# A change to a kernel

A Trainium2 kernel in raw Bass. Each change is traced through the code before it is run; then its result is given, and at the end why.

## The inputs

The reference program's inputs, by name, type and shape:

~~~text
L0_attn_x: float32 [2, 1024, 128]
L0_attn_w_down_q: float32 [64, 128]
L0_attn_w_down_kv: float32 [64, 128]
L0_attn_w_up_q: float32 [1024, 64]
L0_attn_w_up_k: float32 [1024, 64]
L0_attn_w_up_v: float32 [1024, 64]
L0_attn_w_out: float32 [128, 1024]
L0_attn_ln_scale: float32 [128]
L0_attn_ln_bias: float32 [128]
L0_ffn_gate_w: float32 [128, 8]
L0_ffn_gate_b: float32 [8]
L0_ffn_w1: float32 [8, 128, 512]
L0_ffn_b1: float32 [8, 512]
L0_ffn_w2: float32 [8, 512, 128]
L0_ffn_b2: float32 [8, 128]
L0_c: float32 [2, 128]
L0_wmod: float32 [128, 768]
~~~

## The kernel

This version passes the check below. Parts that the changes do not touch are left out, as marked.

~~~python
from contextlib import ExitStack
import numpy as np
import concourse.bass as bass
from concourse import mybir
ALU = mybir.AluOpType
ACT = mybir.ActivationFunctionType
AX = mybir.AxisListType
F32 = mybir.dt.float32
F32R = mybir.dt.float32r
I32 = mybir.dt.int32
P = 128
B, S, D = 2, 1024, 128
# ... lines 13 to 15 left out
HP = H // 2
NPAIR = B * HP
HALF = 512
NSTEP = 2 * TB
NGRP = NSTEP // 2
NMAX = 2 * TB
# ... lines 22 to 39 left out
def build(nc, t, out):
    ctx = ExitStack()
    with ctx:
# ... lines 43 to 70 left out
        at = [0]
        def part(size):
# ... lines 73 to 77 left out
        tmp = part(HALF)
# ... lines 79 to 88 left out
        hi_of, lo_of = (q_hi, k_hi), (q_lo, k_lo)
        one_row = sb("one_row", [P, P], F32R)
        neg_row = sb("neg_row", [P, 2, S], F32R)
        probs = sb("probs", [P, 4, 2, HALF])
# ... lines 93 to 111 left out
        g_tmp, g_abs = [probs[:, 2 + n, 0, :].rearrange("p (b m d) -> p b m d", b=B, m=2) for n in range(2)]
# ... lines 113 to 149 left out
        ps_s = pb("ps_s", (P, 4, HALF))
        ps_m = pb("ps_m", (P, 2, HALF))
        ps_o = pb("ps_o")
        ps_x = pb("ps_x")
        signals = {
            "cond_exp": "exp(-c) is there (scalar)",
            "cond_wide": "silu(c) as equal columns (vector)",
            "mod_product": "a part of the modulations is in PSUM (tensor)",
            "mod_copied": "and in SBUF (scalar)",
            "mod_scales": "1 is added to the scales (vector)",
            "gates": "the gates are kept away from zero (vector)",
            "residual": "a batch's x has its gated first block input (gpsimd)",
            "g_product": "half of the folded output weights is in PSUM (tensor)",
            "g_copied": "and in SBUF (scalar)",
            "g_gated": "one batch's, times its gate (gpsimd)",
            "var_ready": "variances of a batch's tokens, before the attention (vector)",
            "dev_ready": "their roots (scalar)",
            "inv_ready": "the inverse roots of batch 1's and its shifts (vector)",
            "norm0": "batch 0's x is normalised (vector)",
            "norm1": "batch 1's x is normalised (scalar)",
            "modulated": "a step of batch 1's modulation (gpsimd)",
            "tile_norm": "a tile's second normalisation, batch 0 (vector)",
            "tile_norm_1": "the same for batch 1 (scalar)",
            "features_T": "four tiles transposed (tensor)",
            "features": "and scaled and biased in SBUF (scalar)",
            "latent_product": "a part of the latents (tensor)",
            "latent_hi": "its upper bits (scalar)",
            "latent_lo": "its lower bits (batch 0: vector, batch 1: gpsimd)",
            "latent_copied": "batch 1: the whole of it is in SBUF (scalar)",
            "value_product": "a batch's latents with tokens on partitions (tensor)",
            "values": "and in SBUF (scalar)",
            "constants": "vector's constants",
            "tables": "gpsimd's constants",
            "pool_step": "gpsimd's steps that read each other",
            "vector_step": "vector's steps that read each other",
            "weights_split": "a step of the split of a pair's up projections (gpsimd)",
# ... lines 186 to 194 stand in the diff
            "pool_upper": "pair 1: its upper bits (scalar)",
            "pool_lower": "pair 1: its lower bits (gpsimd)",
            "max_product": "both heads' scores of 128 queries for the maxima (tensor)",
            "max_reduced": "their rows' maxima (vector)",
            "max_row": "both heads' maxima of half the queries, negated (vector)",
            "scores": "both heads' scores of a step, less the maximum (tensor)",
            "probs": "their probabilities (scalar)",
            "sums": "values times a step's probabilities, both heads (tensor)",
            "added": "a step is in the sums of probabilities (gpsimd)",
            "den_product": "a pair's denominators; half of the last pair's (tensor)",
            "den_read": "and read (scalar)",
            "den_columns": "half of the last pair's, queries on partitions (tensor)",
            "inverses": "denominators inverted (vector)",
            "sums_copied": "latent sums of half a pair are in SBUF (scalar)",
            "divided": "and divided (vector)",
            "out_product": "half a pair's share of the output (tensor)",
            "out_added": "and added to x (vector)",
            "var2_ready": "variances of batch 0's sums, then of batch 1's by halves (vector)",
            "inv2_step": "a step of batch 0's inverse roots (gpsimd)",
            "inv2_ready": "the inverse roots, batch 0's with their shifts (gpsimd)",
# ... lines 215 to 217 left out
            "norm2_T": "half of it transposed (tensor)",
            "norm2_features": "and in SBUF (scalar)",
            "logit_product": "a batch's logits (tensor)",
            "logits": "biased, less their maximum (vector)",
            "logit_exp": "their exponentials (scalar)",
            "counts": "running counts of the experts' tokens (vector)",
            "counts_before": "summed over partitions (tensor)",
            "weighted": "a batch's tokens times their score (vector)",
            "slots": "first a batch's slots, then its tiles' experts (vector)",
            "slots_T": "a tile of slots transposed (tensor)",
            "slots_in": "and in SBUF (scalar)",
            "hidden_product": "a tile's hidden layer (tensor)",
            "hidden": "with bias and relu (scalar)",
            "y_product": "a tile's outputs (tensor)",
            "y_copied": "and in SBUF (scalar, from tile T_DVE on vector with b2)",
            "finished": "times the gate, plus the tokens' x (vector)",
            "token_ids": "the tokens of a group's slots (vector)",
# ... lines 235 to 250 left out
        LAST = NPAIR - 1
        def n_step(p, st):
            return NSTEP * p + st + 1
# ... lines 254 to 266 left out
        def n_unit(q, u):
            return 4 * (q == 1) + u + 1 if q < 2 else 4 * (q - 1) + u + 1
        def n_up(q, u):
            return n_unit(q, u) + (4 if q >= 2 else 0)
        def uppers(q, n):
            return (s["pool_upper"], n - 4) if q == 1 else (s["upper"], n)
        def lowers(q):
            return (s["pool_lower"], 4) if q == 1 else (s["lower"], all_units(q))
        def all_units(q):
            return n_unit(q, 3)
# ... lines 277 to 281 left out
        def units_of_max(q, n):
            qt, kh = max_tile(n)
            return n_unit(q, max(UNITS.index((0, qt // 4)), UNITS.index((1, kh))))
# ... lines 285 to 289 left out
        T_BANK = [ps_s[:, 0, :], ps_s[:, 1, :], ps_m[:, 0, :], ps_m[:, 1, :]]
        C_BANK = [ps_s[:, 2, :], ps_s[:, 3, :], ps_s[:, 0, :], ps_s[:, 1, :],
                  ps_m[:, 0, :], ps_m[:, 1, :], ps_o[:], ps_x[:]]
        V_BANK = [ps_m[:, 0, :], ps_m[:, 0, :]]
# ... lines 294 to 299 stand in the diff
        count_bank = [ps_x[:], ps_m[:, 1, :]]
        def max_banks(q, n):
            return ps_s[:, 2 * (n % 2):2 * (n % 2) + 2, :] if q == 0 else ps_m[:]
        @block.tensor
        def _(pe):
            pe.wait_ge(s["cond_wide"], 1)
            pe.wait_ge(wmod_in, 16)
            for b in range(B):
                for n in range(2):
                    nc.tensor.matmul(ps_s[:, 2 * b + n, 0:3 * D], c_rep[:, b, :], wmod_sb[:, n * 3 * D:(n + 1) * 3 * D],
                                     start=True, stop=True).then_inc(s["mod_product"], 1)
            def folded():
                pe.wait_ge(vo_in, 32)
                for n, bank in enumerate((ps_m[:, 1, :], ps_o[:])):
# ... lines 314 to 335 left out
            def up(q, u):
                w, c = unit_columns(q, u)
                if u == 0:
                    pe.wait_ge(s["weights_split"], 2 * (q + 1))
                if q == 0 and u == 0:
                    pe.wait_ge(s["latent_lo"], 4)
                if q == 0 and u == 2:
                    pe.wait_ge(s["values"], 1)
                    pe.wait_ge(s["g_copied"], 2)
                if q == 1:
                    pe.wait_ge(s["lower"], n_unit(0, u))
# ... lines 347 to 353 stand in the diff
                src = (cq, ck)[w][:, b * S + c.start:b * S + c.stop]
                for twin, bank in enumerate(unit_banks(q, u)[0:2 if q < 2 else 1]):
                    for n, m in enumerate((wh, wl)):
                        ins = nc.tensor.matmul(bank, m[:, q % 2, w, twin, :], src, start=(n == 0), stop=(n == 1))
                ins.then_inc(s["up_product"], 1)
            def maxima(q, n):
                qt, kh = max_tile(n)
                pe.wait_ge(*uppers(q, units_of_max(q, n)))
                if q == 0 and n < 2:
                    pe.wait_ge(s["up_copied"], n + 1)
                ge(pe, s["max_reduced"], n - 1 if q == 0 else NMAX * q + n)
                bank = max_banks(q, n)
                for h in range(2):
# ... lines 367 to 373 stand in the diff
                ge(pe, s["probs"], n_step(p, st) - 2)
                if kt == 0:
                    pe.wait_ge(row_placed[half], 128 * (p + 1))
                if p > 0 and st == (5 if p == LAST else 3):
                    pe.wait_ge(s["den_read"], n_den(p - 1))
                if 0 < p < LAST and st in (11, 15):
                    pe.wait_ge(s["out_added"], n_part(p - 1, st == 15))
                if p == LAST and st == 13:
                    pe.wait_ge(s["out_added"], n_part(p - 1, 0))
                kc, qc = slice(kt * P, (kt + 1) * P), slice(half * HALF, (half + 1) * HALF)
# ... lines 384 to 393 stand in the diff
            def pv(p, st):
                half, kt = divmod(st, TB)
                pe.wait_ge(s["probs"], n_step(p, st))
                if kt == 0:
                    ge(pe, s["sums_copied"], 2 * p + half)
                for h in range(2):
                    ins = nc.tensor.matmul(ps_o[64 * h:64 * h + 64, :], c_all[:, (p // HP) * TB + kt, :], probs[:, st % 4, h, :],
                                           start=(kt == 0), stop=(kt == TB - 1))
                ins.then_inc(s["sums"], 1)
            def denominators(p, bank):
                for half in range(2):
                    wait_adds(pe, p, TB * half + TB - 1)
                    for h in range(2):
                        ins = nc.tensor.matmul(bank[quarter(2 * half + h), :], ones[:, 0:32], acc[:, buf(p, half), h, :],
                                               start=True, stop=True)
                ins.then_inc(s["den_product"], 1)
            def den_steps(st):
                half, kt = divmod(st, TB)
                for n in range(2):
                    for h in range(2):
                        ins = nc.tensor.matmul(ps_m[quarter(2 * h + n), half, :], ones[:, 0:32], probs[:, (st + n) % 4, h, :],
                                               start=(kt == 0), stop=(kt == TB - 2))
                if kt == TB - 2:
                    ins.then_inc(s["den_product"], 1)
            def den_columns(half):
                pe.wait_ge(s["den_read"], n_den(LAST, half))
                ge(pe, s["out_added"], n_part(LAST, 0) if half else 0)
                for n in range(4):
                    ins = nc.tensor.matmul(ps_m[:, 0, 2 * n:2 * n + 2], den[:, n * P:(n + 1) * P], head_row[:],
                                           start=True, stop=True)
                ins.then_inc(s["den_columns"], 1)
            def last_outputs(half):
                pe.wait_ge(s["sums_copied"], n_part(LAST, half))
                if half == 0:
                    pe.wait_ge(s["inverses"], n_den(LAST, 0))
                pe.wait_ge(s["out_added"], n_part(LAST, half) - 1)
                for n in range(4):
                    for h in range(2):
                        ins = nc.tensor.matmul(last_banks[half][h][:, n * P:(n + 1) * P],
                                               ou[rows(h), buf(LAST, half), n * P:(n + 1) * P],
                                               g_all[rows(h), LAST // HP, LAST % HP, :], start=True, stop=True)
                ins.then_inc(s["out_product"], 1)
            def outputs(p, half, bank):
                pe.wait_ge(s["divided"], n_part(p, half))
                if p % HP == 0 and half == 0:
                    pe.wait_ge(s["g_gated"], p // HP + 1)
                for n in range(4):
                    ins = nc.tensor.matmul(bank[:, n * P:(n + 1) * P], ou[:, buf(p, half), n * P:(n + 1) * P],
                                           g_all[:, p // HP, p % HP, :], start=True, stop=True)
                ins.then_inc(s["out_product"], 1)
# ... lines 444 to 451 left out
            up(0, 0)
            up(0, 1)
            values(0)
            folded()
            up(0, 2)
            up(0, 3)
            up(1, 0)
            up(1, 1)
            for n in range(NMAX):
                maxima(0, n)
                if n == 1:
                    up(1, 2)
                    up(1, 3)
# ... lines 465 to 475 left out
            def h2_features(b, g):
                pe.wait_ge(s["norm2"], g + 2 if b else 1)
                bank = ps_m[:, g, :] if b else ps_x[:]
                if b == 0:
                    pe.wait_ge(*lowers(LAST))
                    ge(pe, s["norm2_features"], g)
                elif g == 0:
                    pe.wait_ge(s["inverses"], n_den(LAST, 1))
                for n in range(4):
                    ins = nc.tensor.transpose(bank[:, n * P:(n + 1) * P], h2[:, TB * b + 4 * g + n, :], ident[:])
                ins.then_inc(s["norm2_T"], 1)
            def logits(b, halves):
                pe.wait_ge(s["norm2_features"], 2 * b + halves[-1] + 1)
                for n in range(4 * halves[0], 4 * halves[-1] + 4):
                    ins = nc.tensor.matmul(logit_bank[b][:, n * E:(n + 1) * E], h2T[:, n * P:(n + 1) * P], gw_sb[:],
                                           start=True, stop=True)
                if halves[-1]:
                    ins.then_inc(s["logit_product"], 1)
            def counts_before(b):
                pe.wait_ge(s["counts"], b + 1)
# ... lines 496 to 548 stand in the diff
            pv(LAST, NSTEP - 1)
            den_columns(1)
            def slots_T(i, k):
                g = k // GS
                if k == NA * GS:
                    pe.wait_ge(tile_in, 16)
                elif k % GS == 0 or k == NA * GS + 1:
                    pe.wait_ge(group_in[g % NR], 16 * (g // NR + 1))
                ge(pe, s["slots_in"], k)
                nc.tensor.transpose(ps_s[:, 2, 0:P], xs[g % NR][:, k % GS, 0:D], ident[:]).then_inc(s["slots_T"], 1)
            expert = {}
            def up_e(i, k):
# ... lines 561 to 567 left out
                for c in range(4):
                    ins = nc.tensor.matmul(ps_s[:, i % 2, c * P:(c + 1) * P], w1_sb[i][:, c * P:(c + 1) * P], xT[i % 2],
# ... lines 570 to 582 left out
            last_outputs(1)
            for k in range(NG * GS):
                up_e(k % NI, k)
                if k == T_LOG[1]:
                    logits(1, (1,))
# ... lines 588 to 594 left out
                if k in T_FEAT:
                    h2_features(1, T_FEAT.index(k))
                if k == T_LOG[0]:
                    logits(1, (0,))
                if k == T_CN:
                    counts_before(1)
            down_e((NG * GS - 1) % NI, NG * GS - 1)
        @block.scalar
        def _(act):
# ... lines 604 to 610 left out
            for n in range(4):
                act.wait_ge(s["mod_product"], n + 1)
                dst = mod[:, n // 2, 3 * (n % 2):3 * (n % 2) + 3, :].rearrange("p a d -> p (a d)")
                nc.scalar.copy(dst, ps_s[:, n, 0:3 * D]).then_inc(s["mod_copied"], 1)
# ... lines 615 to 623 left out
            def folded_out():
                for n, bank in enumerate((ps_m[:, 1, :], ps_o[:])):
                    act.wait_ge(s["g_product"], n + 1)
                    nc.scalar.copy(g_raw[:, n * HALF:(n + 1) * HALF], bank).then_inc(s["g_copied"], 1)
# ... lines 628 to 633 left out
            def latent_upper(n):
# ... lines 635 to 637 left out
                nc.scalar.copy((cq, ck)[w][:, c:c + HALF], C_BANK[n]).then_inc(s["latent_hi"], 1)
                if n >= 4:
                    nc.scalar.copy(latent_raw[n - 4], C_BANK[n][64:128, :]).then_inc(s["latent_copied"], 1)
            def values_out(b):
                act.wait_ge(s["value_product"], b + 1)
                nc.scalar.copy(c_all[:, TB * b:TB * b + TB, :].rearrange("p a l -> p (a l)"), V_BANK[b]).then_inc(s["values"], 1)
            def upper(q, u):
                w, c = unit_columns(q, u)
# ... lines 646 to 655 stand in the diff
            def expo(p, st):
                act.wait_ge(s["scores"], n_step(p, st))
                n = n_step(p, st) - 4
                if n > 0:
                    act.wait_ge(s["sums"], n)
                    if n <= NSTEP * LAST:
                        wait_adds(act, *divmod(n - 1, NSTEP))
                nc.scalar.activation(probs[:, st % 4, :, :], ps_s[:, 2 * (st % 2):2 * (st % 2) + 2, :], ACT.Exp,
                                     scale=SCALE).then_inc(s["probs"], 1)
            def o_out(p, half):
                act.wait_ge(s["sums"], NSTEP * p + TB * half + TB)
                ge(act, s["out_product"], n_part(p, half) - (2 if half else 4))
                nc.scalar.copy(ou[:, buf(p, half), :], ps_o[:]).then_inc(s["sums_copied"], 1)
            def den_out(p, bank, half=0):
                act.wait_ge(s["den_product"], n_den(p, half))
                ge(act, den_cols_in, 64 * p)
                ge(act, s["den_columns"], half)
                nc.scalar.copy(den[:], bank).then_inc(s["den_read"], 1)
# ... lines 674 to 677 left out
            def up_copy(u):
                act.wait_ge(s["up_product"], n_unit(1, u))
                straight, swapped = unit_banks(1, u)
                nc.scalar.copy(turn_a[u], straight)
                nc.scalar.copy(turn_b[u], swapped).then_inc(s["up_copied"], 1)
            def upper_1(u):
                w, c = unit_columns(1, u)
                act.wait_ge(s["pool_rotated"], u + 1)
                nc.scalar.copy(hi_of[w][:, 1, c], turn_a[u]).then_inc(s["pool_upper"], 1)
# ... lines 687 to 690 left out
            upper(0, 0)
            upper(0, 1)
            up_copy(0)
            upper(0, 2)
            up_copy(1)
            upper(0, 3)
# ... lines 697 to 715 left out
            def h2T_out(b, g):
                act.wait_ge(s["norm2_T"], 2 * b + g + 1)
                to = h2T[:, g * HALF:(g + 1) * HALF]
                if b and g:
                    act.wait_ge(mod_col_in, 32)
                    ins = nc.scalar.activation(to, ps_m[:, g, :], ACT.Identity, bias=mod_col[:, 0:1], scale=mod_col[:, 1:2])
                else:
                    ins = nc.scalar.copy(to, ps_m[:, g, :] if b else ps_x[:])
                ins.then_inc(s["norm2_features"], 1)
# ... lines 725 to 754 stand in the diff
                act.wait_ge(s["hidden_product"], k + 1)
                ge(act, s["y_product"], k - 1)
                for c in range(4):
                    ins = nc.scalar.activation(hid[i % 2][:, c * P:(c + 1) * P], ps_s[:, i % 2, c * P:(c + 1) * P], ACT.Relu,
                                               bias=b1_sb[i][:, c:c + 1])
                ins.then_inc(s["hidden"], 1)
            def slots_out(i, k):
                act.wait_ge(s["slots_T"], k + 1)
                ge(act, s["hidden_product"], k - 1)
                nc.scalar.copy(xT[i % 2], ps_s[:, 2, 0:P]).then_inc(s["slots_in"], 1)
            def y_out(i, k):
                act.wait_ge(s["y_product"], k + 1)
                nc.scalar.copy(ys[k % NY], Y_BANK[k % 3][:, 0:D]).then_inc(s["y_copied"], 1)
            slots_out(0, 0)
            for k in range(NA * GS):
# ... lines 770 to 776 left out
                if k == T_LOG[1]:
                    exp_logits(1)
# ... lines 779 to 784 left out
        def _(pool):
# ... lines 786 to 825 left out
            def residual(b, step):
# ... lines 827 to 830 left out
                else:
                    pool.wait_ge(s["residual"], 2 * b + 1)
                    V.tensor_tensor(x_sb[:, tb, :], x_sb[:, tb, :], h0[:, tb, :], ALU.add).then_inc(s["residual"], 1)
            def modulate(step):
# ... lines 835 to 840 left out
                V.tensor_tensor(hb, hb, wide(1, 1 - step), (ALU.mult, ALU.add)[step]).then_inc(s["modulated"], 1)
# ... lines 842 to 851 left out
            def turn_1(u):
# ... lines 853 to 860 left out
                V.tensor_tensor(a, a, b, ALU.add).then_inc(s["pool_rotated"], 1)
# ... lines 862 to 874 left out
            def add(p, st):
                half, kt = divmod(st, TB)
                pool.wait_ge(s["probs"], n_step(p, st))
                if kt == 1:
                    first = probs[:, (st - 1) % 4, :, :]
                    ge(pool, s["den_product"], n_den(p + half - 2))
                else:
                    first = acc[:, buf(p, half), :, :]
                    pool.wait_ge(s["added"], n_add(p, st) - 1)
                V.tensor_tensor(acc[:, buf(p, half), :, :], first, probs[:, st % 4, :, :], ALU.add).then_inc(s["added"], 1)
# ... lines 885 to 895 left out
            def modulate_2(step):
# ... lines 897 to 901 left out
                V.tensor_tensor(hb, hb, wide(0, 4 - step), (ALU.mult, ALU.add)[step]).then_inc(s[("norm2_scaled", "norm2")[step]], 1)
# ... lines 903 to 913 left out
            for p in range(LAST):
                for st in range(NSTEP):
# ... lines 916 to 923 left out
                    if st == 0 and 1 <= p <= 4:
                        pool.wait_ge(s["added"], n_add(p - 1, NSTEP - 1))
# ... lines 926 to 931 left out
            def place(k):
# ... lines 933 to 945 left out
        def _(dve):
# ... lines 947 to 976 left out
            def normalise(dst, src, tiles):
                for k in tiles:
                    ins = V.tensor_scalar(dst[:, k, :], src[:, k, :], mv[:, k, 0:1], sd[:, 0, k:k + 1],
                                          ALU.subtract, ALU.mult)
                    if dst is hn:
# ... lines 982 to 999 left out
            mod_now = lambda m: ps_s[:, 0:1, m * D:(m + 1) * D].to_broadcast([P, TB, D])
            then(V.scalar_tensor_tensor(out=hb, in0=mod_now(1), scalar=1.0, in1=hb, op0=ALU.add, op1=ALU.mult))
            then(V.tensor_tensor(hb, hb, mod_now(0), ALU.add))
# ... lines 1003 to 1013 left out
            def turn(q, u):
                w, c = unit_columns(q, u)
                straight, swapped = unit_banks(q, u)
                n = n_unit(q, u)
                dve.wait_ge(s["up_product"], n_up(q, u))
                V.tensor_tensor(straight, straight, cos_sb[:, c], ALU.mult).then_inc(s["turned"], 1)
                part = tmp[:, 0:c.stop - c.start]
                ge(dve, s["rotated"], n - 1)
                V.tensor_tensor(part, swapped, sin_sb[:, c], ALU.mult).then_inc(s["turned"], 1)
                dve.wait_ge(s["turned"], 2 * n)
                V.tensor_tensor(straight, straight, part, ALU.add).then_inc(s["rotated"], 1)
            def turn_cos(q, u):
                straight, swapped = unit_banks(q, u)
                dve.wait_ge(s["swapped"], n_swap(q, u))
                V.tensor_tensor(straight, straight, cos_sb[:, unit_columns(q, u)[1]], ALU.mult).then_inc(s["turned"], 1)
            def turn_sin(q, u):
                straight, swapped = unit_banks(q, u)
                V.tensor_tensor(swapped, swapped, sin_sb[:, unit_columns(q, u)[1]], ALU.mult).then_inc(s["turned"], 1)
            def turn_sum(q, u):
# ... lines 1033 to 1043 stand in the diff
                dve.wait_ge(s["max_product"], NMAX * q + n + 1)
                ge(dve, s["max_row"], 2 * q + n // TB - 1)
                V.reduce_max(mx[:, :, kh, qt], max_banks(q, n), AX.X).then_inc(s["max_reduced"], 1)
            def neg_max(q, half):
                dve.wait_ge(s["max_reduced"], NMAX * q + TB * (half + 1))
                ge(dve, row_placed[half], 128 * q)
                V.tensor_reduce(nm[:, half, :, :], mx[:, :, :, 4 * half:4 * half + 4].rearrange("p h k t -> p h t k"),
                                AX.X, ALU.max, negate=True).then_inc(s["max_row"], 1)
# ... lines 1052 to 1060 left out
            V.scalar_tensor_tensor(out=gates, in0=g_tmp, scalar=-1.0, in1=gates,
                                   op0=ALU.add, op1=ALU.mult).then_inc(s["gates"], 1)
            dve.wait_ge(rot_in, 32)
            turn(0, 0)
            for u in range(1, 4):
                turn(0, u)
                lower(0, u - 1)
            lower(0, 3)
            for n in range(8):
                reduce_max(0, n)
# ... lines 1071 to 1075 left out
            neg_max(0, 0)
            for n in range(8, NMAX):
                reduce_max(0, n)
            neg_max(0, 1)
            def recip(p):
                dve.wait_ge(den_cols_in, 64 * p + 64)
                V.reciprocal(rc[:], denc[:]).then_inc(s["inverses"], 1)
            def divide(p, half):
                dve.wait_ge(inv_in, 64 * p + 64)
                dve.wait_ge(s["sums_copied"], 2 * p + half + 1)
                o = ou[:, buf(p, half), :]
                V.tensor_tensor(o, o, rr[:, half, :], ALU.mult).then_inc(s["divided"], 1)
            def out_add(p, half, bank):
                dve.wait_ge(s["out_product"], n_part(p, half))
                if p % HP == 0 and half == 0:
                    dve.wait_ge(s["residual"], 2 * (p // HP) + 2)
                k = (p // HP) * TB + 4 * half
                xt = x_sb[:, k:k + 4, :]
                V.tensor_tensor(xt, xt, bank.rearrange("p (t d) -> p t d", d=D), ALU.add).then_inc(s["out_added"], 1)
            def recip_last(half):
                dve.wait_ge(s["den_columns"], half + 1)
                V.reciprocal(rc_col[:, half, :], ps_m[:, 0, 0:8]).then_inc(s["inverses"], 1)
            def out_add_last(half):
                dve.wait_ge(s["out_product"], n_part(LAST, half))
                dve.wait_ge(s["inverses"], n_den(LAST, half))
                for h in range(2):
                    for n in range(4):
                        xt = x_sb[:, TB + 4 * half + n, :]
                        ins = V.scalar_tensor_tensor(out=xt, in0=last_banks[half][h][:, n * P:(n + 1) * P],
                                                     scalar=rc_col[:, half, 2 * n + h:2 * n + h + 1], in1=xt,
                                                     op0=ALU.mult, op1=ALU.add)
# ... lines 1107 to 1123 left out
            def block_out(half):
# ... lines 1125 to 1137 left out
                V.tensor_tensor(h2[:, ts, :], h2[:, ts, :], wide(3), ALU.add).then_inc(s["norm2"], 1)
                dve.wait_ge(s["norm2"], 2)
            def block_rows():
# ... lines 1141 to 1144 left out
                then(V.tensor_tensor(h2[:, ts, :], h2[:, ts, :], wide(3), ALU.add))
# ... lines 1146 to 1149 left out
            def judge(b):
# ... lines 1151 to 1155 left out
                then(V.tensor_tensor(r[2], by_tok(logit_bank[b][:, 0:TB * E]), row(gb_sb[:]), ALU.add))
                then(V.reduce_max(rs[:, 0, :], r[2], AX.X))
                V.tensor_tensor(r[0], r[2], tok(rs[:, 0, :]), ALU.subtract).then_inc(s["logits"], 1)
            def choose(b):
                r = [by_tok(rt[b][:, n, :]) for n in range(8)]
                dve.wait_ge(s["logits"], b + 1)
                then(V.scalar_tensor_tensor(out=r[4], in0=r[0], scalar=0.0, in1=row(rev[:]), op0=ALU.is_equal, op1=ALU.mult))
                then(V.reduce_max(rs[:, 4, :], r[4], AX.X))
# ... lines 1164 to 1166 left out
                then(V.scalar_tensor_tensor(out=r[6], in0=r[5], scalar=-2.0, in1=r[1], op0=ALU.mult, op1=ALU.add))
                V.reciprocal(rs[:, 2, :], rs[:, 1, :])
                then(V.reduce_max(rs[:, 5, :], r[6], AX.X))
# ... lines 1170 to 1173 left out
                then(V.reduce_max(rs[:, 6, :], r[7], AX.X))
                then(V.tensor_tensor(rs[:, 9, :], rs[:, 6, :], rs[:, 8, :], ALU.add))
                then(V.tensor_tensor(rs[:, 11, :], rs[:, 9, :], rs[:, 4, :], ALU.min))
                one_hot, count = rt[b][:, 8, :], rt[b][:, 9, :]
                then(V.tensor_tensor(by_exp(one_hot), rev[:].unsqueeze(2).to_broadcast([P, E, TB]),
                                     rs[:, 11, :].unsqueeze(1).to_broadcast([P, E, TB]), ALU.is_equal))
                V.tensor_tensor_scan(count, again[:], one_hot, 0.0, ALU.mult, ALU.add).then_inc(s["counts"], 1)
# ... lines 1181 to 1184 left out
                then(V.tensor_tensor(rs[:, 10, :], rs[:, 7, :], rs[:, 5, :], ALU.add))
# ... lines 1186 to 1190 left out
            def find_slots(b):
                one_hot, count, at = rt[b][:, 8, :], rt[b][:, 9, :], rt[b][:, 10, :]
                dve.wait_ge(s["counts_before"], b + 1)
# ... lines 1194 to 1197 left out
                then(V.tensor_tensor_scan(cn[:, 3, :], ones_sq[:, 0:E], cn[:, 2, :], 0.0, ALU.mult, ALU.add))
                then(V.tensor_tensor(cn[:, 4, :], cn[:, 3, :], cn[:, 2, :], ALU.subtract))
                then(V.scalar_tensor_tensor(out=cn[:, 5, :], in0=cn[:, 4, :], scalar=float(P), in1=before,
                                            op0=ALU.mult, op1=ALU.add))
                then(V.tensor_tensor(by_exp(at), by_exp(count), cn[:, 5, :].unsqueeze(2).to_broadcast([P, E, TB]), ALU.add))
                then(V.tensor_tensor(at, at, one_hot, ALU.mult))
                then(V.reduce_sum(rs[:, 0, :], at.rearrange("p (e t) -> p t e", e=E), AX.X))
                V.tensor_scalar_add(slot[:, b * TB:(b + 1) * TB], rs[:, 0, :], -1.0).then_inc(s["slots"], 1)
                scaled(b)
                then(V.tensor_tensor(cmp3[:], cn[:, 3, :].unsqueeze(2).to_broadcast([P, E, NSL]),
                                     tix[:].unsqueeze(1).to_broadcast([P, E, NSL]), ALU.is_le))
# ... lines 1209 to 1247 stand in the diff
            recip(p - 1)
            find_slots(0)
            divide(p - 1, 0)
            divide(p - 1, 1)
            out_add(p - 1, 0, ps_s[:, 3, :])
            out_add(p - 1, 1, ps_x[:])
# ... lines 1254 to 1261 left out
            def y_out(i, k):
# ... lines 1263 to 1265 left out
                V.tensor_tensor(y, Y_BANK[k % 3][:, 0:D], b2_sb[i], ALU.add).then_inc(s["y_copied"], 1)
                finish(k)
            def finish(k):
# ... lines 1269 to 1271 left out
                V.tensor_tensor(y, y, xs[k // GS % NR][:, k % GS, D + PAD:ROW], ALU.add).then_inc(s["finished"], 1)
# ... lines 1273 to 1300 left out
        def _(sp):
# ... lines 1302 to 1304 left out
            def max_rows(q, half):
                sp.wait_ge(s["max_row"], 2 * q + half + 1)
                if q >= 2:
                    sp.wait_ge(s["scores"], n_step(q - 2, TB * half + TB - 1))
# ... lines 1309 to 1360 left out
            max_rows(0, 0)
            max_rows(0, 1)
            weights(3)
            for p in range(NPAIR):
# ... lines 1365 to 1371 stand in the diff
                    den_cols(p - 1, (0, 1))
                    inv_rows(p - 1, (0, 1))
                    inv_spread(p - 1, (0, 1))
                if p < LAST:
# ... lines 1376 to 1420 left out
def layout(i):
    def up(w):
        w = np.asarray(w).reshape(HP, 2, DH // 2, 2, LAT).transpose(0, 4, 1, 3, 2)
        w = np.stack([w, w[:, :, :, ::-1]], 2).reshape(HP, LAT, 2, P)
        return np.concatenate([w, w], 1)
    cos, sin = tables()
    f = lambda a: np.ascontiguousarray(np.asarray(a))
    return {
# ... lines 1429 to 1434 left out
        "wqk": f(np.stack([up(i["L0_attn_w_up_q"]), up(i["L0_attn_w_up_k"])], 2)),
# ... lines 1436 to 1455 left out
~~~

## The check

Each version is built for the chip and then run in the instruction-level simulator with its race detector on. The run must end, and the outputs must be finite and agree with the reference within bounds. A version can fail by a data race, a semaphore race, a deadlock, NaN or inf, wrong values, a read of memory that it has not written, or a refusal by the build. The simulator fills memory that was never written with NaN and refuses most reads of bytes that still belong to an earlier tile. The race detector takes semaphore waits and drains, with what follows from them, as order. Queue order serves between TensorE's matmuls and transposes, except in the row-tile case below; on another engine it does not order a compute instruction's write after an earlier compute instruction's read, whatever the distance. It also counts as data races, when nothing orders them, two engines on one PSUM bank and 32-partition quadrant, reads included; two matmuls from different row tiles of one tiling mode into one bank and quadrant; and two Pool instructions in which different Q7 cores both read or both write the same 16 partitions, the cores being counted from each operand's start partition. A wait on an engine's compute instruction covers its earlier compute instructions. Most reads of SBUF or PSUM bytes last written under another tensor's name are refused, padding included.

## Change 1, to the kernel above

~~~diff
--- before.py
+++ after.py
@@ -186,9 +186,9 @@
             "up_product": "a part of q or k and its swapped twin are in PSUM (tensor)",
             "turned": "a product with cos or sin (vector)",
             "swapped": "its halves of 32 rows changed places, in SBUF (scalar)",
-            "rotated": "their sum: a part of the rotated q or k, in PSUM (vector)",
+            "rotated": "their sum: a part of the rotated q or k, in PSUM (pair 0) or SBUF (vector)",
             "upper": "its upper bits (scalar)",
-            "lower": "its lower bits; its banks are free (vector)",
+            "lower": "its lower bits; its place is free (vector)",
             "up_copied": "pair 1: a part and its twin are in SBUF (scalar)",
             "pool_turned": "pair 1: a product with cos or sin (gpsimd)",
             "pool_rotated": "pair 1: their sum (gpsimd)",
@@ -294,6 +294,8 @@
         U_BANKS = [(ps_s[:, 0, :], ps_s[:, 1, :]), (ps_s[:, 2, :], ps_s[:, 3, :]), (ps_m[:, 0, :], ps_m[:, 1, :]), (ps_o[:], ps_x[:])]
         def unit_banks(q, u):
             return U_BANKS[u] if q < 2 else (ps_x[:], tmp)
+        def turned_at(q, u):
+            return U_BANKS[u][0] if q < 2 else tmp
         last_banks = [(ps_m[:, 0, :], ps_x[:]), (ps_x[:], ps_m[:, 1, :])]
         Y_BANK = [ps_s[:, 3, :], ps_o[:], ps_x[:]]
         logit_bank = [ps_x[:], ps_m[:, 0, :]]
@@ -347,7 +349,7 @@
                 if q == 2 and u == 0:
                     pe.wait_ge(s["latent_copied"], 4)
                 elif q >= 2:
-                    pe.wait_ge(s["lower"], n_unit(q, u) - 1)
+                    pe.wait_ge(s["rotated"], n_unit(q, u) - 1)
                 if q == HP and u == 0:
                     pe.wait_ge(s["latent_lo"], 8)
                 b = q // HP
@@ -367,7 +369,8 @@
                     ins = nc.tensor.matmul(bank[:, h, :], q_hi[rows(h), q % 3, qt * P:(qt + 1) * P],
                                            k_hi[rows(h), q % 3, kh * HALF:(kh + 1) * HALF], start=True, stop=True)
                 ins.then_inc(s["max_product"], 1)
-            def score(p, st):
+            def score(p, st, between=None):
+                at, q, n = between or (0, 0, 0)
                 half, kt = divmod(st, TB)
                 if st == 0:
                     pe.wait_ge(*lowers(p))
@@ -384,10 +387,14 @@
                 bank = [ps_s[:, 2 * (st % 2) + h, :] for h in range(2)]
                 for h in range(2):
                     nc.tensor.matmul(bank[h], k_hi[rows(h), p % 3, kc], q_hi[rows(h), p % 3, qc], start=True, stop=False)
+                if at == 1:
+                    maxima(q, n)
                 for h in range(2):
                     nc.tensor.matmul(bank[h], k_lo[rows(h), p % 3, kc], q_hi[rows(h), p % 3, qc], start=False, stop=False)
                 for h in range(2):
                     nc.tensor.matmul(bank[h], k_hi[rows(h), p % 3, kc], q_lo[rows(h), p % 3, qc], start=False, stop=False)
+                if at == 3:
+                    maxima(q, n)
                 for h in range(2):
                     ins = nc.tensor.matmul(bank[h], one_row[rows(h), :], neg_row[rows(h), p % 2, qc], start=False, stop=True)
                 ins.then_inc(s["scores"], 1)
@@ -496,53 +503,67 @@
                 last_tile = rt[b][:, 9, :].rearrange("p (e t) -> p e t", e=E)[:, :, TB - 1]
                 nc.tensor.matmul(count_bank[b][:, 0:E], tri[:], last_tile, start=True, stop=True)
                 nc.tensor.matmul(count_bank[b][:, E:2 * E], ones_sq[:], last_tile, start=True, stop=True).then_inc(s["counts_before"], 1)
-            for p in range(NPAIR):
-                for g in range(NGRP):
-                    if p < LAST:
-                        maxima(p + 1, 2 * g)
-                    score(p, 2 * g)
-                    score(p, 2 * g + 1)
-                    if p < LAST:
-                        maxima(p + 1, 2 * g + 1)
-                    if p == LAST - 1:
-                        if g in (2, 3):
-                            h2_features(0, g - 2)
-                        if g == 4:
-                            logits(0, (0, 1))
-                    if p == LAST and g == 1:
-                        pe.wait_ge(s["max_reduced"], NMAX * NPAIR)
-                    if p == LAST and g > 0:
-                        pe.wait_ge(s["probs"], n_step(p, 2 * g - 1))
-                        den_steps(2 * g - 2)
-                    if p + 2 <= LAST and g % 2:
-                        up(p + 2, g // 2)
-                    for n in (2 * g - 2, 2 * g - 1):
-                        if n >= 0:
-                            pv(p, n)
-                        elif p > 0:
-                            pv(p - 1, NSTEP + n)
-                    if p == LAST:
-                        if g == 3:
-                            counts_before(0)
-                        if g in (1, 5):
-                            pe.wait_ge(s["probs"], n_step(p, 2 * g + 1))
-                        if g == 1:
-                            denominators(p - 1, ps_s[:, 2, :])
-                        if g == 5:
-                            outputs(p - 1, 0, ps_s[:, 3, :])
-                            outputs(p - 1, 1, ps_x[:])
-                            den_columns(0)
-                        if g == 6:
-                            last_outputs(0)
+            def values_of(p, first, count):
+                for n in range(first, first + count):
+                    if n >= 0:
+                        pv(p, n)
                     elif p > 0:
-                        if g in (0, 4, 6):
-                            pe.wait_ge(s["probs"], n_step(p, 2 * g + 1))
-                        if g == 0:
-                            denominators(p - 1, ps_s[:, 2, :])
-                        if g == 4:
-                            outputs(p - 1, 0, ps_s[:, 3, :])
-                        if g == 6:
-                            outputs(p - 1, 1, ps_s[:, 3, :])
+                        pv(p - 1, NSTEP + n)
+            def odd_group(p, g):
+                if p == 0 or g not in (5, 7):
+                    maxima(p + 1, 2 * g)
+                score(p, 2 * g)
+                score(p, 2 * g + 1, (1, p + 1, 2 * g + 1))
+                if p == LAST - 1 and g == 3:
+                    h2_features(0, 1)
+            def even_group(p, g):
+                score(p, 2 * g, (3, p + 1, 2 * g))
+                score(p, 2 * g + 1)
+                maxima(p + 1, 2 * g + 1)
+                if p == LAST - 1 and g == 2:
+                    h2_features(0, 0)
+                if p == LAST - 1 and g == 4:
+                    logits(0, (0, 1))
+                if p + 2 <= LAST:
+                    up(p + 2, g // 2)
+                values_of(p, 2 * g - 4, 4)
+                if p > 0 and g == 0:
+                    pe.wait_ge(s["probs"], n_step(p, 2 * g + 1))
+                    denominators(p - 1, ps_s[:, 2, :])
+                if p > 0 and g in (4, 6):
+                    maxima(p + 1, 2 * g + 2)
+                    pe.wait_ge(s["probs"], n_step(p, 2 * g + 1))
+                    outputs(p - 1, g // 2 - 2, ps_s[:, 3, :])
+            def last_group(g):
+                p = LAST
+                score(p, 2 * g)
+                score(p, 2 * g + 1)
+                if g == 1:
+                    pe.wait_ge(s["max_reduced"], NMAX * NPAIR)
+                if g > 0:
+                    pe.wait_ge(s["probs"], n_step(p, 2 * g - 1))
+                    den_steps(2 * g - 2)
+                    values_of(p, 2 * g - 2, 2)
+                else:
+                    values_of(p, -4, 4)
+                if g == 3:
+                    counts_before(0)
+                if g in (1, 5):
+                    pe.wait_ge(s["probs"], n_step(p, 2 * g + 1))
+                if g == 1:
+                    denominators(p - 1, ps_s[:, 2, :])
+                if g == 5:
+                    outputs(p - 1, 0, ps_s[:, 3, :])
+                    outputs(p - 1, 1, ps_x[:])
+                    den_columns(0)
+                if g == 6:
+                    last_outputs(0)
+            for p in range(LAST):
+                for g in range(0, NGRP, 2):
+                    even_group(p, g)
+                    odd_group(p, g + 1)
+            for g in range(NGRP):
+                last_group(g)
             pe.wait_ge(s["probs"], NSTEP * NPAIR)
             den_steps(NSTEP - 2)
             pv(LAST, NSTEP - 2)
@@ -646,10 +667,10 @@
                 act.wait_ge(s["rotated"], n_unit(q, u))
                 if q >= 3:
                     act.wait_ge(s["scores"], n_step(q - 3, NSTEP - 1))
-                nc.scalar.copy(hi_of[w][:, q % 3, c], unit_banks(q, u)[0]).then_inc(s["upper"], 1)
+                nc.scalar.copy(hi_of[w][:, q % 3, c], turned_at(q, u)).then_inc(s["upper"], 1)
             def swap(q, u):
                 act.wait_ge(s["up_product"], n_up(q, u))
-                act.wait_ge(s["rotated"], n_unit(q, u) - 1)
+                act.wait_ge(s["lower"], n_unit(q, u) - 1)
                 for j in range(4):
                     ins = nc.scalar.copy(tmp[quarter(j), :], ps_x[quarter(j ^ 1), :])
                 ins.then_inc(s["swapped"], 1)
@@ -725,30 +746,35 @@
             def exp_logits(b):
                 act.wait_ge(s["logits"], b + 1)
                 nc.scalar.activation(rt[b][:, 1, :], rt[b][:, 0, :], ACT.Exp).then_inc(s["logit_exp"], 1)
-            for p in range(NPAIR):
+            for p in range(LAST):
                 for g in range(NGRP):
-                    if p > 0 and g == (2 if p == LAST else 1):
-                        den_out(p - 1, ps_s[:, 2, :])
-                    if g == 5 and p == LAST:
-                        den_out(p, ps_m[:, 0, :])
-                    if g == 1 and 2 <= p + 1 <= LAST:
-                        upper(p + 1, 3)
-                    if g in (3, 5, 7) and p + 2 <= LAST:
-                        upper(p + 2, g // 2 - 1)
+                    if g % 2 == 0 and p + 2 <= LAST:
+                        swap(p + 2, g // 2)
                     expo(p, 2 * g)
                     expo(p, 2 * g + 1)
-                    if g % 2 and p + 2 <= LAST:
-                        swap(p + 2, g // 2)
                     if g == 0 and p > 0:
                         o_out(p - 1, 1)
+                        den_out(p - 1, ps_s[:, 2, :])
                     if g == 4:
                         o_out(p, 0)
+                    if g % 2 == 0 and p + 2 <= LAST:
+                        upper(p + 2, g // 2)
                     if p == HP + 2 and g in (3, 4, 5, 6):
                         h2_rows(range(2 * g - 6, 2 * g - 4))
                     if p == LAST - 1 and g in (2, 3):
                         h2T_out(0, g - 2)
-                    if p == LAST and g == 0:
-                        exp_logits(0)
+            for g in range(NGRP):
+                if g == 2:
+                    den_out(LAST - 1, ps_s[:, 2, :])
+                if g == 5:
+                    den_out(LAST, ps_m[:, 0, :])
+                expo(LAST, 2 * g)
+                expo(LAST, 2 * g + 1)
+                if g == 0:
+                    o_out(LAST - 1, 1)
+                    exp_logits(0)
+                if g == 4:
+                    o_out(LAST, 0)
             den_out(LAST, ps_m[:, 1, :], 1)
             o_out(LAST, 1)
             def hidden(i, k):
@@ -1033,11 +1059,11 @@
                 straight, swapped = unit_banks(q, u)
                 n = n_unit(q, u)
                 dve.wait_ge(s["turned"], 2 * n)
-                V.tensor_tensor(straight, straight, swapped, ALU.add).then_inc(s["rotated"], 1)
+                V.tensor_tensor(turned_at(q, u), straight, swapped, ALU.add).then_inc(s["rotated"], 1)
             def lower(q, u):
                 w, c = unit_columns(q, u)
                 dve.wait_ge(s["upper"], n_unit(q, u))
-                V.tensor_tensor(lo_of[w][:, q % 3, c], unit_banks(q, u)[0], hi_of[w][:, q % 3, c].bitcast(F32),
+                V.tensor_tensor(lo_of[w][:, q % 3, c], turned_at(q, u), hi_of[w][:, q % 3, c].bitcast(F32),
                                 ALU.subtract).then_inc(s["lower"], 1)
             def reduce_max(q, n):
                 qt, kh = max_tile(n)
@@ -1209,39 +1235,34 @@
                 then(V.reduce_sum(tcount[:], cmp3[:].rearrange("p e t -> p t e"), AX.X))
                 V.tensor_scalar(eid[:, b * NSL:(b + 1) * NSL], tcount[:], float(E - 1), None, ALU.min).then_inc(s["slots"], 1)
                 dve.wait_ge(s["slots"], 2 * b + 2)
-            for p in range(NPAIR):
-                for g in range(NGRP):
-                    if g == 5 and 1 <= p < LAST:
-                        out_add(p - 1, 0, ps_s[:, 3, :])
-                    if g == 7 and 1 <= p < LAST:
-                        out_add(p - 1, 1, ps_s[:, 3, :])
-                    if p < LAST:
-                        reduce_max(p + 1, 2 * g)
-                    q, u = (p + 2, g // 2 - 1) if g > 1 else (p + 1, 3)
-                    if 2 <= q <= LAST:
-                        if g % 2:
-                            lower(q, u)
-                        else:
-                            turn_cos(q, u)
-                            turn_sin(q, u)
-                    if p < LAST:
-                        reduce_max(p + 1, 2 * g + 1)
-                        if g % 4 == 3:
-                            neg_max(p + 1, g // 4)
-                    if 2 <= q <= LAST and g % 2 == 0:
-                        turn_sum(q, u)
-                    if 0 < p < LAST:
-                        if g == 1:
-                            recip(p - 1)
-                        if g == 3:
-                            divide(p - 1, 0)
-                        if g == 5:
-                            divide(p - 1, 1)
+            for p in range(LAST):
+                for g in range(0, NGRP, 2):
+                    u = g // 2
+                    reduce_max(p + 1, 2 * g)
+                    if 2 <= p + 1 and g == 0:
+                        lower(p + 1, 3)
+                    if p + 2 <= LAST and g > 0:
+                        lower(p + 2, u - 1)
+                    if p > 0 and g == 2:
+                        recip(p - 1)
+                    reduce_max(p + 1, 2 * g + 1)
+                    if p > 0 and g in (4, 6):
+                        divide(p - 1, u - 2)
+                    if p + 2 <= LAST:
+                        turn_cos(p + 2, u)
+                        turn_sin(p + 2, u)
+                        turn_sum(p + 2, u)
                     if p == HP + 1:
                         if g in (2, 4):
                             block_stats(T0[2 * g - 4:2 * g])
                         if g == 6:
                             block_norm(T0)
+                    reduce_max(p + 1, 2 * g + 2)
+                    if p > 0 and g in (4, 6):
+                        out_add(p - 1, u - 2, ps_s[:, 3, :])
+                    reduce_max(p + 1, 2 * g + 3)
+                    if g in (2, 6):
+                        neg_max(p + 1, g // 4)
             p = LAST
             judge(0)
             choose(0)
@@ -1365,7 +1386,7 @@
                 if p > 0:
                     max_rows(p, 1)
                     if p == LAST:
-                        sp.wait_ge(s["rotated"], all_units(LAST))
+                        sp.wait_ge(s["lower"], all_units(LAST))
                         sp.wait_ge(s["weights_split"], 2 * NPAIR)
                         sp.wait_ge(s["g_gated"], B)
                         expert_weights(0, E)
~~~

### Trace

1. Hunks, in diff order.
- Comments on "rotated" and "lower".
- `turned_at`: for q >= 2 the rotated sum is in `tmp` (SBUF); for pair 0 it stays in the first bank of `U_BANKS[u]`.
- `up`: q >= 2 waits "rotated" n-1 in place of "lower" n-1 before writing `ps_x`.
- `score`: may call `maxima` after its first or third pair of matmuls (`ps_m` between writes to `ps_s`).
- PE loop: `even_group`, `odd_group`, `last_group`; `pv` in fours, `up(p+2, u)` at g = 2u instead of 2u+1, denominators and outputs moved.
- Scalar: `upper` reads `turned_at`; `swap` waits "lower" n-1; the main loop is reordered.
- Vector: `turn_sum` writes `tmp`, `lower` reads it; the main loop is reordered.
- Sync: waits "lower" instead of "rotated" before `expert_weights`.

2. Constants. TB = 8 (16 steps, 8 groups, 16 maxima). `g_raw` is filled by two copies of 512 columns, which suggests 1024 = HP * 128, so HP = 8, LAST = 15; the line defining H is left out. `n_unit` for q = 2 gives 5..8, pair 1 being counted by pool; q = 3 gives 9..12.

3. Is `ps_x` free when `up(q,u)` writes? Take q = 3, u = 0: the wait is "rotated" 8, the sum of (2,3). Readers of `ps_x` for (2,3): the scalar copies in `swap`, ending in "swapped"; `turn_cos`, which waits "swapped"; `turn_sum`, which waits `turned` 2n and increments "rotated". All precede it. `upper` and `lower` no longer touch `ps_x`. For (2,0) the wait is still `latent_copied` 4, after the copy from `C_BANK[7]`, which is `ps_x`. No bank conflict here.

4. Is `tmp` free when `swap(q,u)` writes? The readers of the former contents are `upper` (scalar) and `lower` (vector). Scalar queue order does not order a write after a read, but `swap` waits "lower" n-1, and that `lower` waited for "upper". Both reads are covered. For q = 2, u = 0 the wait is "lower" 4, after pair 0's `turn`, whose `part` is `tmp`. Whether the `part` region has other overlapping owners at that time is in left-out lines.

5. Read after write on `tmp`. `turn_sin` reads after "swapped", which `turn_cos` waited for on the same queue. `turn_sum` waits `turned` 2n, so in-place out = in1 follows the product. `upper` waits "rotated"; `lower` waits "upper". Operands: `turn_sum` takes one PSUM and one SBUF input; `lower` takes two SBUF inputs that must start in one quadrant, and both tiles have all 128 partitions. Legal, and the output rows are 512 wide as before.

6. Does the slot q % 3 survive? `upper(p+2, 0)` runs at group 0 of pair p and waits `scores` of (p-1, 15). Low parts follow through "upper". Closed.

7. Does `score` with `maxima` inside break accumulation? The inner matmuls go to `ps_m`, the scores to `ps_s`; the Trainium skill says `first_mm` clears only the bank of its output. Head h always uses row tile h and bank h in both, so no two row tiles meet in one bank.

8. Are all 16 maxima issued, in order? For p > 0: g = 0 gives 0, 1; g = 1 gives 2, 3; g = 4 gives 8, 9 and then 10 at its end; `odd_group(5)` skips 10 and gives 11; likewise 14 and 15. For p = 0 the skip is off and so is the early call. Vector's order is 2g, 2g+1, 2g+2, 2g+3, with `neg_max` after 7 and 15. The counts agree.

9. Can probabilities and sums deadlock? In `even_group(p,g)` the scores 2g and 2g+1 wait for steps 2g-2 and 2g-1, both before scalar's group g. Scalar begins with `swap`, which needs `up`; PE issues `up` after maxima 2g+1, which needs `reduce_max` 2g. Then `pv` 2g-4..2g-1 follow; `expo(2g)` needs sum 2g-4 and `expo(2g+3)` needs 2g-1, all issued there. `odd_group` scores need probs 2g and 2g+1, now reachable. At g = 6, `pv` 8 waits `sums_copied` 2p+1, from `o_out(p,0)` at scalar group 4, which waits `pv` 7, issued at g = 4. Progress holds.

10. `swap(p+2,0)` at the start of p: it waits `lower(p+1,3)`. Vector does that after `reduce_max(p+1,0)`, whose maxima is inside `score(p,0)`; this needs `upper(p+1,3)`, done by scalar at p-1, group 6. No cycle. `upper(p+2,u)` comes after the exponentials and waits for `turn_sum`, after `divide` at g = 4 or 6; `divide` needs `sums_copied` and DMAs fed by `recip` at g = 2 and `den_out` at g = 0. That chain runs forward.

11. Bank 2 of `ps_s`: `denominators(p-1)` follow `probs` of step 1, whose `expo` needs sum (p-1,13), issued just before. `score(p,3)` waits `den_read`. Bank 3: outputs at g = 4 follow `probs` of step 9, and `score(p,11)` waits `out_added`; vector adds after `reduce_max` 10, whose maxima PE issued before the outputs. Half 1 has 13 and 15 in the same roles. Ordered.

12. `rr` is overwritten later than `divide(p-2,1)`, now at g = 6: outputs(p-2,1) waits "divided", and later PE `denominators` lead to `den_read` and the DMAs. Ordered even though `divide` moved.

13. `up(p+2,0)` now waits `weights_split` one group earlier. If pool split pair p+2 only after steps of pair p, this would hang. Pool's lines are left out; `weights(3)` is loaded just before sync's pair loop, consistent with pairs 0..2 prepared beforehand. Nothing printed shows a failure.

14. Last pair: `last_group(0)` runs `pv` (14,12..15), so `expo(15,0..3)` proceed; `o_out(14,1)` waits for the last of them. Group 1 waits all maxima reduced before `den_steps` writes `ps_m`, then `pv` 0, 1, which free `expo` 4, 5. For `h2_features(0,0)`, `lowers(LAST)` comes from `lower(15,3)` at p = 14, g = 0. `h2_features(0,1)` needs `h2T_out(0,0)`, after `expo` 5, whose sum 1 comes at g = 2. Sync's wait on "lower" covers the later reads of `tmp`.

15. Weighing. No fault is found in the printed lines. The riskiest new access is `swap` overwriting `tmp`, closed by `act.wait_ge(s["lower"], n_unit(q, u) - 1)`; the remaining risk is a hang through pool's unseen split order or overlap in the `part` region. The forecast is a pass.

Verdict before the run: it passes the check (chance of passing: 80 in 100).

### Result

The version failed with a data race.

~~~text
PsumBankConflict: PSUM bank conflict (core 0): PE WRITE(ps_s) and the earlier DVE READ(ps_s) both use PSUM bank 0, partitions 0-31, and nothing orders them: the earlier instruction is DVE instruction #148 and engine PE is only synchronized with DVE instructions through #147.
Prior Instruction I-9758 : DVE TensorReduce wait:S[s_max_product]>=15 out=[dt.float32@mx_set+7:[[32, 128], [16, 2]]] in=[dt.float32@ps_s_set:[[2048, 128], [512, 2], [1, 512]]] op=AluOpType.max axis=AxisListType.X  update:S[s_max_reduced]++1
Current Instruction I-263 :  PE Matmult wait:S[row_placed0]>=128 out=[dt.float32@ps_s_set:[[2048, 128], [1, 512]]] in=[dt.float32r@q_hi_set:[[3072, 64], [1, 512]], dt.float32r@k_hi_set:[[3072, 64], [1, 128]]] start_tensor_calc=True stop_tensor_calc=False tile_size=(64, 128) tile_position=(0, 0) 
~~~

## Trying a fix

The DVE read waits `max_product` 15, so it is `reduce_max(0, 14)`; for pair 0, `max_banks` puts n = 14 in banks 0 and 1 of `ps_s`. The PE write is the first matmul of `score(0, 0)`, whose `row_placed[0]` wait of 128 covers only `neg_max(0, 0)`, after eight reductions. The strongest earlier PE wait on the reductions is `maxima(0, 15)`'s, 14: instruction #147, not #148. Before the change, `maxima(1, 0)` preceded `score(0, 0)` and waited for 16. `even_group` now calls it inside, after three pairs of matmuls: `score(p, 2 * g, (3, p + 1, 2 * g))`. A repair must order step 0's first write after the reductions. A wait in `score` keeps the interleaving. Later pairs' maxima use `ps_m`, so only pair 0 needs it.

~~~diff
--- before.py
+++ after.py
@@ -375,4 +375,6 @@
                 if st == 0:
                     pe.wait_ge(*lowers(p))
+                if p == 0 and st == 0:
+                    pe.wait_ge(s["max_reduced"], NMAX)
                 ge(pe, s["probs"], n_step(p, st) - 2)
                 if kt == 0:
~~~

The count `NMAX` = 16 covers `reduce_max(0, 14)` and `reduce_max(0, 15)`, so all four banks of `ps_s` are free before steps 0 and 1. All sixteen maxima of pair 0 are issued before `score(0, 0)`, and `maxima(1, 0)` already asked for the same count, so the wait adds no cycle. What remains is a fault hidden behind this one, most likely pool's unseen split order against the earlier `up(p + 2, 0)`. A pass is likely. Chance of passing: 86 in 100.

The patched version passed the check.

The run confirms that the wait closes the race and that no second fault shows in the check; the patched version was not run on a chip. It cures the fault with one reduction more order than needed: `score(0, 0)` writes banks 0 and 1, for which 15 would do. Given up is the overlap of tile 15's reduction with that step's first three pairs of matmuls.

## Why change 1 failed

The check counts two engines in one PSUM bank and quadrant with nothing ordering them as a race, reads included. Before the change, the wait inside `maxima(1, 0)` protected the first score on PE's queue. A chip would be harmed whenever the two overlap: the Trainium skill's PSUM page says that such an access is not arbitrated, raises `PSUM_COLLISION` and spoils data. A write that came wholly before the read would also spoil the maximum: the reduction would take step 0's partial scores in place of the products that it waited for. How often either would happen was not run.

The trace in hindsight. What step 7 says of accumulation and row tiles holds, but it left a question out. It asked whether `maxima` inside `score` breaks accumulation or brings two row tiles into one bank, and found that the two use different banks. It did not ask what the moved call's wait, `ge(pe, s["max_reduced"], n - 1 if q == 0 else NMAX * q + n)`, had protected while it stood before the score.

Step 8 counted which maxima are issued and in which order, and step 9 checked the waits of a general group's scores for deadlock only. Neither asked who had used `ps_s` last before the first trip, p = 0 and g = 0, where the previous users are pair 0's maxima rather than an earlier step's scores.

The printed `max_banks` (`if q == 0`) and the wait in `maxima` were enough to raise the question. Part of PE's code before the first score is left out, and it is the message that settles that no wait there covers `reduce_max(0, 14)`. Step 15's ranking of `tmp` as the riskiest access therefore missed the bank handover. Its other worry, a hang through pool's split order, did not come about in the patched version's run.

To carry over. When a call containing a wait is moved later on its queue, list the accesses that now precede the wait. Check, for the first trip as well as for a general one, which earlier conflicting access of another engine only that wait had ordered before them; in PSUM, any access to the same bank and quadrant conflicts, reads included.
